# A change to a kernel

A Trainium2 kernel in Tile. Each change is traced through the code before it is run; then its result is given, and at the end why.

## The inputs

The reference program's inputs, by name, type and shape:

~~~text
L0_attn_x: float32 [1, 2048, 512]
L0_attn_Wq: float32 [2048, 512]
L0_attn_Wk: float32 [512, 512]
L0_attn_Wv: float32 [512, 512]
L0_attn_Wo: float32 [512, 2048]
L0_ffn_w_cls: float32 [64, 512]
L0_ffn_bias: float32 [64]
L0_ffn_w_gate_up: float32 [32, 512, 512]
L0_ffn_w_down: float32 [32, 256, 512]
~~~

## The kernel

This version passes the check below.

~~~python
from contextlib import ExitStack
import concourse.bass as bass
import concourse.tile as tile
from concourse import mybir
from concourse.bass import ts
from concourse.masks import make_identity
from concourse._compat import with_exitstack
F32 = mybir.dt.float32
I32 = mybir.dt.int32
BF16 = mybir.dt.bfloat16
AF = mybir.ActivationFunctionType
ALU = mybir.AluOpType
AX = mybir.AxisListType
PSUM = bass.MemoryType.PSUM
DRAM = bass.MemoryType.DRAM
P = 128
S = 2048
D = 512
H = 16
G = 4
R = H // G
HD = 128
SB = 512
NSB = S // SB
NC = SB // P
KD = D // P
E = 32
EZ = 64
TOPK = 8
CAP = 256
Q = 4
NQ = E // Q
SL = P // Q
C2 = SL + P
NCOL = NQ + 2 * E
FI = 256
NU = 10
AHEAD_W = 5
SCALE = 1.5
BIG = 16384.0
NONE = 4096
LISTED = S // P - 2
NS = P * NCOL
XW = D + E
XR = S + P
@with_exitstack
def linattn_moe(
    ctx: ExitStack,
    tc: tile.TileContext,
    x: bass.AP,
    wqT: bass.AP,
    wkT: bass.AP,
    wvT: bass.AP,
    woT: bass.AP,
    wcT: bass.AP,
    bias: bass.AP,
    wgu: bass.AP,
    wdn: bass.AP,
    cosT: bass.AP,
    sinT: bass.AP,
    out: bass.AP,
):
    nc = tc.nc
    dram = ctx.enter_context(tc.tile_pool(name="dram", bufs=1, space=DRAM))
    const = ctx.enter_context(tc.tile_pool(name="const", bufs=1))
    rows = dram.tile([XR, XW], F32, name="rows")
    acc = dram.tile([XR, D], F32, name="acc")
    slots = [dram.tile([NS, 1], I32, name=f"slots{k}") for k in range(TOPK)]
    recip = [[dram.tile([R, SL, P], F32, name=f"recip_{sb}_{g}") for g in range(G)] for sb in range(NSB)]
    ident = const.tile([P, P], F32, name="ident")
    make_identity(nc, ident)
    causal = const.tile([P, P], F32, name="causal")
    nc.gpsimd.memset(causal, 1.0)
    nc.gpsimd.affine_select(
        out=causal, in_=causal, compare_op=ALU.is_ge, fill=0.0, base=0,
        pattern=[[1, P]], channel_multiplier=-1,
    )
    before = const.tile([P, P], F32, name="before")
    nc.gpsimd.memset(before, 1.0)
    nc.gpsimd.affine_select(
        out=before, in_=before, compare_op=ALU.is_gt, fill=0.0, base=0,
        pattern=[[1, P]], channel_multiplier=-1,
    )
    ones = const.tile([P, P], F32, name="ones")
    nc.gpsimd.memset(ones, 1.0)
    pick = const.tile([P, NC, SL], F32, name="pick")
    nc.gpsimd.memset(pick, 0.0)
    for c in range(NC):
        nc.gpsimd.memset(pick[:, c, c : c + 1], 1.0)
    zend = const.tile([P, G], F32, name="zend")
    mhalf = const.tile([P, NC], F32, name="mhalf")
    nc.gpsimd.memset(mhalf, -0.5)
    off_e = const.tile([P, E], F32, name="off_e")
    nc.gpsimd.iota(off_e, pattern=[[-1, NQ], [-SL * NCOL, Q]], base=int(BIG), channel_multiplier=0,
                   allow_small_or_imprecise_dtypes=True)
    off_2 = const.tile([P, E], F32, name="off_2")
    nc.gpsimd.iota(off_2, pattern=[[1 - 2 * Q, NQ], [SL * NCOL - 2, Q]], base=SL * NCOL - NQ,
                   channel_multiplier=0, allow_small_or_imprecise_dtypes=True)
    places = const.tile([P, SL], F32, name="places")
    nc.gpsimd.iota(places, pattern=[[1, SL]], base=0, channel_multiplier=0,
                   allow_small_or_imprecise_dtypes=True)
    tok2 = const.tile([P, S // P, 2], BF16, name="tok2")
    nc.gpsimd.iota(tok2[:, :, 0], pattern=[[0, S // P]], base=0, channel_multiplier=1,
                   allow_small_or_imprecise_dtypes=True)
    nc.gpsimd.iota(tok2[:, :, 1], pattern=[[1, S // P]], base=-NONE // P, channel_multiplier=0,
                   allow_small_or_imprecise_dtypes=True)
    held = const.tile([P, NQ, 2], F32, name="held")
    nc.gpsimd.memset(held, 0.0)
    nobody_f = const.tile([P, NQ], F32, name="nobody_f")
    nc.gpsimd.iota(nobody_f, pattern=[[0, NQ]], base=S, channel_multiplier=1,
                   allow_small_or_imprecise_dtypes=True)
    bits = const.tile([P, E // 2], F32, name="bits")
    nc.gpsimd.memset(bits[:, 0:1], 1.0)
    for i in (1, 2, 4, 8):
        nc.gpsimd.tensor_scalar(bits[:, i : 2 * i], bits[:, :i], float(2 ** i), None, ALU.mult)
    mine = const.tile([P, Q], F32, name="mine")
    nc.gpsimd.memset(mine, 0.0)
    for j in range(Q):
        nc.gpsimd.memset(mine[ts(j, SL), j : j + 1], 1.0)
    tok = const.tile([P, S // P], I32, name="tok")
    nc.gpsimd.iota(tok, pattern=[[P, S // P]], base=0, channel_multiplier=1)
    nobody = const.tile([P, NCOL], I32, name="nobody")
    nc.gpsimd.iota(nobody, pattern=[[0, NCOL]], base=S, channel_multiplier=1)
    selcum = const.tile([P, E], F32, name="selcum")
    nc.gpsimd.memset(selcum, 0.0)
    bias_r = const.tile([P, EZ], F32, name="bias_r")
    wc = const.tile([P, KD, EZ], F32, name="wc")
    idx = const.tile([P, 2 * E], I32, name="idx")
    idx_8b = const.tile([P, TOPK, NQ], I32, name="idx_8b")
    idx_m_f = const.tile([P, NQ], F32, name="idx_m_f")
    ai_last = const.tile([P, TOPK], I32, name="ai_last")
    flags = const.tile([P, 4], I32, name="flags")
    slots_v = [t.rearrange("(p j) o -> p (j o)", p=P) for t in slots]
    units = ctx.enter_context(tc.tile_pool(name="units", bufs=NU))
    weights = {}
    more_units = []
    def load_pair(i):
        home = units if i % 5 < 3 else more_units[0]
        tag = "unit" if home is units else "more"
        for e in (2 * i, 2 * i + 1):
            gu = home.tile([P, KD, 2, FI // P, P], F32, tag=tag, name=f"gu_{e}")
            nc.sync.dma_start(out=gu.rearrange("p k a c f -> p k (a c f)"),
                              in_=wgu[e].rearrange("(k p) f -> p k f", p=P))
            weights[e] = gu
        dn = home.tile([P, 2, FI // P, D], F32, tag=tag, name=f"dn_{i}")
        for j in range(2):
            nc.sync.dma_start(out=dn[:, j], in_=wdn[2 * i + j].rearrange("(k p) f -> p k f", p=P))
            weights[2 * i + j] = weights[2 * i + j], dn[:, j]
    def list_further(ch, ai):
        for k in range(TOPK):
            nc.gpsimd.indirect_dma_start(
                out=slots[k][:, :],
                out_offset=bass.IndirectOffsetOnAxis(ap=ai[:, k : k + 1], axis=0),
                in_=tok[:, ch : ch + 1],
                in_offset=None,
                bounds_check=NS - 1,
                oob_is_err=False,
            )
    with ExitStack() as ph:
        wts = ph.enter_context(tc.tile_pool(name="wts", bufs=1))
        blk = ph.enter_context(tc.tile_pool(name="blk", bufs=2))
        xnp = ph.enter_context(tc.tile_pool(name="xnp", bufs=1))
        qkp = ph.enter_context(tc.tile_pool(name="qkp", bufs=2))
        zp = ph.enter_context(tc.tile_pool(name="zp", bufs=1))
        rdp = ph.enter_context(tc.tile_pool(name="rdp", bufs=NC))
        rowp = ph.enter_context(tc.tile_pool(name="rowp", bufs=NC))
        vap = ph.enter_context(tc.tile_pool(name="vap", bufs=NC))
        otp = ph.enter_context(tc.tile_pool(name="otp", bufs=G))
        stp = ph.enter_context(tc.tile_pool(name="stp", bufs=2))
        tmp = ph.enter_context(tc.tile_pool(name="tmp", bufs=2))
        sml = ph.enter_context(tc.tile_pool(name="sml", bufs=2))
        p_tr = ph.enter_context(tc.tile_pool(name="p_tr", bufs=2, space=PSUM))
        p_pj = ph.enter_context(tc.tile_pool(name="p_pj", bufs=2, space=PSUM))
        p_sc = ph.enter_context(tc.tile_pool(name="p_sc", bufs=1, space=PSUM))
        p_o = ph.enter_context(tc.tile_pool(name="p_o", bufs=2, space=PSUM))
        p_ms = ph.enter_context(tc.tile_pool(name="p_ms", bufs=1, space=PSUM))
        def load_row(ch, use):
            t = rowp.tile([P, D], F32, tag="row", name=f"x{use}_{ch}")
            nc.sync.dma_start(out=t, in_=x[ts(ch, P), :])
            return t
        def load_block(sb):
            xs = [load_row(sb * NC + c, "n") for c in range(NC)]
            if sb == 0:
                first_weights()
            cs = blk.tile([P, SB], F32, tag="cs", name=f"cs_{sb}")
            nc.sync.dma_start(out=cs, in_=cosT[:, ts(sb, SB)])
            sn = blk.tile([P, SB], F32, tag="sn", name=f"sn_{sb}")
            nc.sync.dma_start(out=sn, in_=sinT[:, ts(sb, SB)])
            return xs, cs, sn
        wk = units.tile([P, KD, G * HD], F32, tag="unit", name="wk")
        wv = units.tile([P, KD, G * HD], F32, tag="unit", name="wv")
        wq = [units.tile([P, KD, R * HD], F32, tag="unit", name=f"wq_{g}") for g in range(G)]
        wo = [units.tile([P, R, D], F32, tag="unit", name=f"wo_{g}") for g in range(G)]
        def first_weights():
            nc.sync.dma_start(out=wk, in_=wkT.rearrange("(k p) o -> p k o", p=P))
            nc.sync.dma_start(out=wq[0], in_=wqT[:, ts(0, R * HD)].rearrange("(k p) o -> p k o", p=P))
        blocks = {0: load_block(0)}
        nc.sync.dma_start(out=wv, in_=wvT.rearrange("(k p) o -> p k o", p=P))
        for g in range(1, G):
            nc.sync.dma_start(out=wq[g], in_=wqT[:, ts(g, R * HD)].rearrange("(k p) o -> p k o", p=P))
        for g in range(G):
            nc.sync.dma_start(out=wo[g], in_=woT[ts(g, R * HD), :].rearrange("(h p) o -> p h o", p=P))
        nc.sync.dma_start(out=wc, in_=wcT.rearrange("(k p) o -> p k o", p=P))
        nc.sync.dma_start(out=bias_r, in_=bias.to_broadcast([P, EZ]))
        def rstd_of(var, n, name):
            v = sml.tile([P, n], F32, tag=f"lnv{n}", name=f"lnv_{name}")
            nc.vector.tensor_scalar(v, var, 1e-5, None, ALU.add)
            r = sml.tile([P, n], F32, tag=f"lnr{n}", name=f"lnr_{name}")
            rstd_of.last = nc.gpsimd.tensor_tensor(r, v, mhalf[:, :n], ALU.pow)
            return r
        def norm_block(sb):
            xs, _, _ = blocks[sb]
            mv = sml.tile([P, NC, 2], F32, tag="mv4", name=f"mv_{sb}")
            for c in range(NC):
                st = sml.tile([P, 6], F32, tag="st", name=f"st_{sb}_{c}")
                nc.vector.bn_stats(st, xs[c])
                nc.vector.bn_aggr(mv[:, c, :], st)
            rstd = rstd_of(mv[:, :, 1], NC, f"{sb}")
            xT = xnp.tile([P, KD, SB], F32, tag="xT", name=f"xT_{sb}")
            for c in range(NC):
                xn = xs[c]
                nc.vector.tensor_scalar(
                    xn, xn, mv[:, c, 0:1], rstd[:, c : c + 1], ALU.subtract, ALU.mult
                )
                pt = p_tr.tile([P, KD, P], F32, tag="tr", name=f"pxt_{sb}_{c}")
                for k in range(KD):
                    nc.tensor.transpose(pt[:, k, :], xn[:, ts(k, P)], ident)
                nc.scalar.copy(xT[:, :, ts(c, P)], pt)
            return xT
        def values(sb, c, xT):
            pv = p_pj.tile([P, G, HD], F32, tag="pj", name=f"pv_{sb}_{c}")
            pvf = pv.rearrange("p g d -> p (g d)")
            for k in range(KD):
                nc.tensor.matmul(pvf, lhsT=xT[:, k, ts(c, P)], rhs=wv[:, k, :],
                                 start=(k == 0), stop=(k == KD - 1))
            va = vap.tile([P, G, HD], F32, tag="va", name=f"va_{sb}_{c}")
            nc.scalar.copy(va, pv)
            return va
        def rope_feature(dst, ps, sb, name):
            _, cs, sn = blocks[sb]
            b = tmp.tile([P, SB], F32, tag="rb", name=f"rb_{name}")
            hh = HD // 2
            nc.vector.tensor_tensor(dst, ps, cs, ALU.mult)
            nc.vector.tensor_tensor(b[:hh], ps[hh:], sn[hh:], ALU.mult)
            nc.vector.tensor_tensor(b[hh:], ps[:hh], sn[:hh], ALU.mult)
            nc.vector.tensor_tensor(dst, dst, b, ALU.add)
            nc.vector.tensor_scalar(b, dst, 0.0, None, ALU.min)
            nc.scalar.activation(b, b, AF.Exp)
            nc.vector.scalar_tensor_tensor(dst, dst, 0.0, b, ALU.max, ALU.add)
        def project(sb, g, xT):
            kT = qkp.tile([P, SB], F32, tag="kT", name=f"kT_{sb}_{g}")
            pk = p_pj.tile([P, SB], F32, tag="pj", name=f"pk_{sb}_{g}")
            for k in range(KD):
                nc.tensor.matmul(pk, lhsT=wk[:, k, ts(g, HD)], rhs=xT[:, k, :],
                                 start=(k == 0), stop=(k == KD - 1))
            rope_feature(kT, pk, sb, f"k{sb}_{g}")
            zT = zp.tile([P, SB], F32, tag="zT", name=f"zT_{sb}_{g}")
            nc.vector.tensor_tensor_scan(zT, ones[:, 0:1].to_broadcast([P, SB]), kT,
                                         zend[:, g : g + 1] if sb else 0.0, ALU.mult, ALU.add)
            if sb < NSB - 1:
                nc.scalar.copy(zend[:, g : g + 1], zT[:, SB - 1 :])
            qT = qkp.tile([P, R, SB], F32, tag="qT", name=f"qT_{sb}_{g}")
            for r in range(R):
                pq = p_pj.tile([P, SB], F32, tag="pj", name=f"pq_{sb}_{g}_{r}")
                for k in range(KD):
                    nc.tensor.matmul(pq, lhsT=wq[g][:, k, ts(r, HD)], rhs=xT[:, k, :],
                                     start=(k == 0), stop=(k == KD - 1))
                rope_feature(qT[:, r, :], pq, sb, f"q{sb}_{g}_{r}")
            pd = p_tr.tile([P, P], F32, tag="tr", name=f"pd_{sb}_{g}")
            for c in range(NC):
                cc = ts(c, P)
                qz = tmp.tile([P, R, P], F32, tag="qz", name=f"qz_{sb}_{g}_{c}")
                nc.vector.tensor_tensor(qz, qT[:, :, cc], zT[:, cc].unsqueeze(1).to_broadcast([P, R, P]),
                                        ALU.mult)
                for r in range(R):
                    nc.tensor.matmul(pd[ts(r, SL)], lhsT=pick[:, c, :], rhs=qz[:, r, :],
                                     start=(c == 0), stop=(c == NC - 1))
            rd = sml.tile([P, P], F32, tag="rd", name=f"rd_{sb}_{g}")
            nc.vector.tensor_scalar(rd, pd, 1e-6, None, ALU.add)
            nc.vector.reciprocal(rd, rd)
            nc.sync.dma_start(out=recip[sb][g].rearrange("r m t -> (r m) t"), in_=rd)
            rds = []
            for c in range(NC):
                t = rdp.tile([P, R, P], F32, tag="rds", name=f"rds_{sb}_{g}_{c}")
                nc.sync.dma_start(out=t, in_=recip[sb][g][:, c, :].unsqueeze(0).to_broadcast([P, R, P]))
                rds.append(t)
            return kT, qT, rds
        state = [None] * G
        def attend(sb, g, c, proj, va, oT):
            kT, qT, rds = proj
            n = f"{sb}_{g}_{c}"
            cc = ts(c, P)
            psc = p_sc.tile([P, R, P], F32, tag="sc", name=f"psc_{n}")
            nc.tensor.matmul(psc, lhsT=kT[:, cc], rhs=qT[:, :, cc], start=True, stop=True)
            at = tmp.tile([P, R, P], F32, tag="at", name=f"at_{n}")
            nc.vector.tensor_tensor(at, psc, causal.unsqueeze(1).to_broadcast([P, R, P]), ALU.mult)
            old = state[g]
            po = p_o.tile([P, R, P], F32, tag="o", name=f"po_{n}")
            if old is not None:
                nc.tensor.matmul(po, lhsT=old, rhs=qT[:, :, cc], start=True, stop=False)
            nc.tensor.matmul(po, lhsT=va[:, g, :], rhs=at, start=(old is None), stop=True)
            nc.vector.tensor_tensor(oT[:, :, cc], po, rds[c], ALU.mult)
            if sb < NSB - 1 or c < NC - 1:
                pk = p_tr.tile([P, HD], F32, tag="tr", name=f"pk_{n}")
                nc.tensor.transpose(pk, kT[:, cc], ident)
                kk = tmp.tile([P, HD], F32, tag="kk", name=f"kk_{n}")
                nc.scalar.copy(kk, pk)
                pst = p_ms.tile([P, HD], F32, tag="ms", name=f"pst_{n}")
                nc.tensor.matmul(pst, lhsT=kk, rhs=va[:, g, :], start=True, stop=True)
                new = stp.tile([P, HD], F32, tag=f"st{g}", name=f"state_{n}")
                if old is None:
                    nc.vector.tensor_copy(new, pst)
                else:
                    nc.vector.tensor_tensor(new, pst, old, ALU.add)
                state[g] = new
        def output(sb, c, oTs, between=None):
            ch = sb * NC + c
            x1 = load_row(ch, "1")
            px = p_pj.tile([P, D], F32, tag="pj", name=f"px_{ch}")
            for h in range(H):
                if between is not None and h == H // 2:
                    between()
                nc.tensor.matmul(px, lhsT=oTs[h // R][:, h % R, ts(c, P)], rhs=wo[h // R][:, h % R, :],
                                 start=(h == 0), stop=(h == H - 1))
            nc.vector.tensor_tensor(x1, px, x1, ALU.add)
            nc.scalar.dma_start(out=acc[ts(ch, P), :], in_=x1)
            st = sml.tile([P, 6], F32, tag="st", name=f"st2_{ch}")
            nc.vector.bn_stats(st, x1)
            mv = sml.tile([P, 2], F32, tag="mv", name=f"mv2_{ch}")
            nc.vector.bn_aggr(mv, st)
            rstd = rstd_of(mv[:, 1:2], 1, f"2_{ch}")
            xw = tmp.tile([P, XW], F32, tag="xw", name=f"xw_{ch}")
            nc.vector.tensor_scalar(xw[:, :D], x1, mv[:, 0:1], rstd, ALU.subtract, ALU.mult)
            return xw
        def route(ch, xw):
            pt = p_tr.tile([P, KD, P], F32, tag="tr", name=f"prt_{ch}")
            for k in range(KD):
                nc.tensor.transpose(pt[:, k, :], xw[:, ts(k, P)], ident)
            xrT = tmp.tile([P, KD, P], F32, tag="qz", name=f"xrT_{ch}")
            nc.scalar.copy(xrT, pt)
            pl = p_ms.tile([P, EZ], F32, tag="ms", name=f"pl_{ch}")
            for k in range(KD):
                nc.tensor.matmul(pl, lhsT=xrT[:, k, :], rhs=wc[:, k, :],
                                 start=(k == 0), stop=(k == KD - 1))
            nmx = sml.tile([P, 1], F32, tag="nmx", name=f"nmx_{ch}")
            nc.vector.tensor_reduce(nmx, pl, AX.X, ALU.max, negate=True)
            sc = sml.tile([P, EZ], F32, tag="scr", name=f"scr_{ch}")
            nc.scalar.activation(sc, pl, AF.Exp, bias=nmx)
            sm = sml.tile([P, 1], F32, tag="sm", name=f"sm_{ch}")
            nc.vector.tensor_reduce(sm, sc, AX.X, ALU.add)
            nc.vector.reciprocal(sm, sm)
            nc.vector.tensor_scalar(sc, sc, sm, None, ALU.mult)
            sb_ = sml.tile([P, EZ], F32, tag="sbias", name=f"sbias_{ch}")
            nc.vector.tensor_tensor(sb_, sc, bias_r, ALU.add)
            t8 = sml.tile([P, TOPK], F32, tag="t8", name=f"t8_{ch}")
            nc.vector.max(out=t8, in_=sb_)
            rest = sml.tile([P, EZ], F32, tag="rest", name=f"rest_{ch}")
            nc.vector.match_replace(out=rest, in_to_replace=t8, in_values=sb_, imm_value=-3.0e38)
            sel = sml.tile([P, EZ], F32, tag="sel", name=f"sel_{ch}")
            nc.vector.tensor_tensor(sel, sb_, rest, ALU.not_equal)
            nc.vector.tensor_tensor(sc, sc, sel, ALU.mult)
            ws = sml.tile([P, 1], F32, tag="ws", name=f"ws_{ch}")
            nc.vector.tensor_reduce(ws, sc, AX.X, ALU.add)
            nc.vector.tensor_scalar(ws, ws, 1e-20, None, ALU.add)
            nc.vector.reciprocal(ws, ws)
            nc.vector.tensor_scalar(sc, sc, ws, SCALE, ALU.mult, ALU.mult)
            wz = sml.tile([P, 1], F32, tag="wz", name=f"wz_{ch}")
            nc.vector.tensor_reduce(wz, sc[:, E:], AX.X, ALU.add)
            nc.vector.tensor_scalar(wz, wz, 1.0, None, ALU.add)
            nc.vector.tensor_scalar(xw[:, D:], sc[:, :E], wz, None, ALU.mult)
            nc.scalar.dma_start(out=rows[ts(ch, P), :], in_=xw)
            pp = p_ms.tile([P, E], F32, tag="ms", name=f"pp_{ch}")
            nc.tensor.matmul(pp, lhsT=before, rhs=sel[:, :E], start=True, stop=False)
            nc.tensor.matmul(pp, lhsT=ones, rhs=selcum, start=False, stop=True)
            nc.vector.tensor_tensor(selcum, selcum, sel[:, :E], ALU.add)
            pos = sml.tile([P, E], F32, tag="pos", name=f"pos_{ch}")
            nc.vector.tensor_copy(pos, pp)
            if ch >= LISTED:
                free = sml.tile([P, E], F32, tag="hi", name=f"free_{ch}")
                nc.vector.tensor_scalar(free, sel[:, :E], -float(NONE), float(NONE), ALU.mult, ALU.add)
                nc.vector.tensor_tensor(free, pos, free, ALU.add)
                here = tmp.tile([P, E, SL], BF16, tag="rb", name=f"here_{ch}")
                ph_ = p_ms.tile([P, NQ, 2], F32, tag="ms", name=f"ph_{ch}")
                for i in range(2):
                    es = slice(i * E // 2, (i + 1) * E // 2)
                    nc.vector.tensor_tensor(here[:, es],
                                            free[:, es].unsqueeze(2).to_broadcast([P, E // 2, SL]),
                                            places.unsqueeze(1).to_broadcast([P, E // 2, SL]), ALU.is_equal)
                    for q in range(i * NQ // 2, (i + 1) * NQ // 2):
                        nc.tensor.matmul(ph_[:, q, :],
                                         lhsT=here[:, Q * q : Q * (q + 1), :].rearrange("p e s -> p (e s)"),
                                         rhs=tok2[:, ch, :], start=True, stop=True)
                nc.vector.tensor_tensor(held, held, ph_, ALU.add)
            hi = sml.tile([P, E], F32, tag="hi", name=f"hi_{ch}")
            nc.vector.tensor_scalar(hi, pos, float(C2), float(P * NCOL - 1), ALU.is_ge, ALU.mult)
            mi = sml.tile([P, E], F32, tag="mi", name=f"mi_{ch}")
            nc.vector.scalar_tensor_tensor(mi, pos, float(SL), off_2, ALU.is_ge, ALU.mult)
            ad = sml.tile([P, E], F32, tag="ad", name=f"ad_{ch}")
            nc.vector.scalar_tensor_tensor(ad, pos, -float(NCOL), off_e, ALU.mult, ALU.add)
            nc.vector.tensor_tensor(hi, hi, mi, ALU.add)
            nc.vector.tensor_tensor(ad, ad, hi, ALU.add)
            ok = sml.tile([P, E], F32, tag="ok", name=f"ok_{ch}")
            nc.vector.scalar_tensor_tensor(ok, pos, float(CAP), sel[:, :E], ALU.is_lt, ALU.mult)
            nc.vector.tensor_tensor(ad, ad, ok, ALU.mult)
            a8 = sml.tile([P, TOPK], F32, tag="a8", name=f"a8_{ch}")
            nc.vector.max(out=a8, in_=ad)
            ai = ai_last
            if ch < S // P - 1:
                ai = sml.tile([P, TOPK], I32, tag="ai", name=f"ai_{ch}")
            nc.vector.tensor_scalar(ai, a8, -1.0, BIG, ALU.mult, ALU.add)
            return ch, ai
        def route_and_list(ch, xw):
            list_further(*route(ch, xw))
        xTs = {0: norm_block(0)}
        for t in slots_v:
            nc.gpsimd.dma_start(out=t, in_=nobody)
        zeros = tmp.tile([P, XW], F32, tag="xw", name="zeros")
        nc.gpsimd.memset(zeros, 0.0)
        nc.gpsimd.dma_start(out=rows[S:XR, :], in_=zeros)
        nc.gpsimd.dma_start(out=acc[S:XR, :], in_=zeros[:, :D])
        projs = {(0, 0): project(0, 0, xTs[0])}
        oTs = {}
        waiting = []
        for sb in range(NSB):
            last = sb == NSB - 1
            if not last:
                blocks[sb + 1] = load_block(sb + 1)
            for g in range(G):
                if g == 0:
                    vas = [values(sb, c, xTs[sb]) for c in range(NC)]
                if g + 1 < G:
                    projs[sb, g + 1] = project(sb, g + 1, xTs[sb])
                elif not last:
                    xTs[sb + 1] = norm_block(sb + 1)
                    projs[sb + 1, 0] = project(sb + 1, 0, xTs[sb + 1])
                if last and g == G - 1:
                    for i in range(2):
                        load_pair(i)
                oT = otp.tile([P, R, SB], F32, tag="oT", name=f"oT_{sb}_{g}")
                oTs[sb, g] = oT
                for c in range(NC):
                    attend(sb, g, c, projs[sb, g], vas[c], oT)
                    if g == G - 1:
                        if c != 1 and waiting:
                            route_and_list(*waiting.pop(0))
                        if c >= 1:
                            waiting.append((sb * NC + c - 1,
                                            output(sb, c - 1, [oTs[sb, i] for i in range(G)])))
            listed = []
            if last:
                for k in range(TOPK):
                    nc.sync.dma_start(out=idx_8b[:, k, :], in_=slots_v[k][:, :NQ])
                idx_m = sml.tile([P, NQ], I32, tag="idx_m", name="idx_m", bufs=1)
                nc.vector.tensor_reduce(idx_m, idx_8b.rearrange("p k c -> p c k"), AX.X, ALU.min)
                nc.vector.tensor_copy(idx_m_f, idx_m)
            xw = output(sb, NC - 1, [oTs[sb, i] for i in range(G)],
                        (lambda: listed.append(route(*waiting.pop(0)))) if last else None)
            with tc.issue_after(rstd_of.last.ins):
                for one in listed:
                    list_further(*one)
            while waiting:
                route_and_list(*waiting.pop(0))
            if last:
                route(sb * NC + NC - 1, xw)
            else:
                waiting.append((sb * NC + NC - 1, xw))
        pc = p_ms.tile([P, E], F32, tag="ms", name="pc")
        nc.tensor.matmul(pc, lhsT=ones, rhs=selcum, start=True, stop=True)
        big = sml.tile([P, 2, 2, E // 2], F32, tag="big", name="big")
        for i, n in enumerate((SL, C2)):
            nc.vector.tensor_scalar(big[:, i].rearrange("p a b -> p (a b)"), pc, float(n) + 0.5, None,
                                    ALU.is_ge)
        bigf = big.rearrange("p i a b -> p (i a) b")
        nc.vector.tensor_tensor(bigf, bigf, bits.unsqueeze(1).to_broadcast([P, 4, E // 2]), ALU.mult)
        bsum = sml.tile([P, 4], F32, tag="bsum", name="bsum")
        nc.vector.tensor_reduce(bsum, bigf, AX.X, ALU.add)
        nc.vector.tensor_copy(flags, bsum)
    more_units.append(ctx.enter_context(tc.tile_pool(name="more", bufs=6)))
    xgp = ctx.enter_context(tc.tile_pool(name="xgp", bufs=1))
    xep = ctx.enter_context(tc.tile_pool(name="xep", bufs=2))
    yp = ctx.enter_context(tc.tile_pool(name="yp", bufs=4))
    q_tr = ctx.enter_context(tc.tile_pool(name="q_tr", bufs=2, space=PSUM))
    q_gu = ctx.enter_context(tc.tile_pool(name="q_gu", bufs=2, space=PSUM))
    q_ta = ctx.enter_context(tc.tile_pool(name="q_ta", bufs=2, space=PSUM))
    q_y = ctx.enter_context(tc.tile_pool(name="q_y", bufs=2, space=PSUM))
    NF = FI // P
    M2 = CAP - C2
    EARLY = 3
    FIRST = 2
    AHEAD = Q
    idx8 = xgp.tile([P, TOPK, 2 * E], I32, name="idx8")
    idx_f = xgp.tile([P, NQ], F32, name="idx_f")
    idx_b = xgp.tile([P, NQ], I32, name="idx_b")
    idx_s = xgp.tile([P, NQ], I32, name="idx_s")
    same = xgp.tile([P, NQ, P], F32, name="same")
    _, words = nc.values_load_multi_w_load_instructions(
        flags[0:1, :], min_val=0, max_val=65535,
        skip_runtime_bounds_check_because="a sum of 16 different powers of two below 2^16",
    )
    def more(i, e):
        return (words[2 * i + e // 16] >> (e % 16)) & 1
    xg_b = [xgp.tile([P, XW], F32, name=f"xg_b{i}") for i in range(NQ)]
    xg_o = [xgp.tile([P, XW], F32, name=f"xg_o{i}") for i in range(AHEAD + 1)]
    xg_t = [xgp.tile([P, XW], F32, name=f"xg_t{i}") for i in range(AHEAD + 1)]
    for t in xg_o + xg_t:
        nc.scalar.mul(t, ident[:, 0:1].to_broadcast([P, XW]), 0.0)
    nc.vector.scalar_tensor_tensor(idx_f, held[:, :, 1], float(P), held[:, :, 0], ALU.mult, ALU.add)
    nc.vector.scalar_tensor_tensor(idx_f, idx_f, float(NONE), idx_m_f, ALU.add, ALU.min)
    nc.vector.tensor_copy(idx_b, idx_f)
    def find_same():
        dup = xep.tile([P, NQ], F32, tag="dup", name="dup")
        for i in range(NQ // Q):
            pr = q_tr.tile([P, Q, P], F32, tag="tr", name=f"pr_{i}")
            for j in range(Q):
                q = i * Q + j
                nc.tensor.matmul(pr[:, j, :], lhsT=idx_f[:, q : q + 1].to_broadcast([P, P]), rhs=ident,
                                 start=True, stop=True)
            qs = slice(i * Q, (i + 1) * Q)
            nc.vector.tensor_tensor(same[:, qs, :], pr, idx_f[:, qs].unsqueeze(2).to_broadcast([P, Q, P]),
                                    ALU.is_equal)
            later = yp.tile([P, Q, P], F32, tag="z", name=f"later_{i}", bufs=2)
            nc.vector.tensor_tensor(later, same[:, qs, :], before.unsqueeze(1).to_broadcast([P, Q, P]),
                                    ALU.mult)
            nc.vector.tensor_reduce(dup[:, qs], later, AX.X, ALU.max)
        row = xep.tile([P, NQ], F32, tag="row", name="row")
        nc.vector.tensor_tensor(row, nobody_f, idx_f, ALU.subtract)
        nc.vector.tensor_tensor(row, row, dup, ALU.mult)
        nc.vector.tensor_tensor(row, row, idx_f, ALU.add)
        nc.vector.tensor_copy(idx_s, row)
    def column(e, i):
        return idx[:, 2 * e + i : 2 * e + i + 1]
    def gather(t, i, n):
        return nc.gpsimd.indirect_dma_start(
            out=t,
            out_offset=None,
            in_=rows[:, :],
            in_offset=bass.IndirectOffsetOnAxis(ap=i, axis=0),
            bounds_check=n - 1,
            oob_is_err=False,
        )
    def gather_over(e):
        with tc.If(more(0, e)):
            gather(xg_o[e % (AHEAD + 1)], column(e, 0), S)
            gather(xg_t[e % (AHEAD + 1)], column(e, 1), S)
    def scatter(y, i):
        nc.gpsimd.indirect_dma_start(
            out=acc[:, :],
            out_offset=bass.IndirectOffsetOnAxis(ap=i, axis=0),
            in_=y,
            in_offset=None,
            bounds_check=XR - 1,
            compute_op=ALU.add,
        )
    def transposed(n, xg, xeT, m):
        pt = q_tr.tile([P, KD, P], F32, tag="tr", name=f"pe_{n}")
        for k in range(KD):
            nc.tensor.transpose(pt[:, k, :], xg[:, ts(k, P)], ident)
        nc.vector.tensor_copy(xeT, pt[:, :, :m])
    def group_up(q):
        xg = xg_b[q]
        xeT = xep.tile([P, KD, P], F32, tag="xeT_b", name=f"xeT_b{q}")
        transposed(f"b{q}", xg, xeT, P)
        wg = xep.tile([P, Q], F32, tag="wg", name=f"wg_{q}")
        nc.vector.tensor_tensor(wg, xg[:, D + Q * q : D + Q * (q + 1)], mine, ALU.mult)
        w = xep.tile([P, 1], F32, tag="w", name=f"w_{q}")
        nc.vector.tensor_reduce(w, wg, AX.X, ALU.add)
        acts = []
        for c in range(NF):
            pu = q_gu.tile([P, 2, P], F32, tag="gu", name=f"pu_b{q}_{c}")
            for k in range(KD):
                for j in range(Q):
                    nc.tensor.matmul(pu[ts(j, SL)], lhsT=xeT[:, k, ts(j, SL)],
                                     rhs=weights[Q * q + j][0][:, k, :, c, :],
                                     start=(k == 0), stop=(k == KD - 1))
            act = xep.tile([P, P], F32, tag=f"act_b{c}", name=f"act_b{q}_{c}")
            nc.scalar.activation(act, pu[:, 0, :], AF.Silu)
            nc.vector.scalar_tensor_tensor(act, act, w, pu[:, 1, :], ALU.mult, ALU.mult)
            acts.append(act)
        return acts
    def group_down(q, acts):
        py = q_y.tile([P, D], F32, tag="y", name=f"py_b{q}")
        for c, act in enumerate(acts):
            pa = q_ta.tile([P, P], F32, tag="ta", name=f"pa_{q}_{c}")
            nc.tensor.transpose(pa, act, ident)
            aT = xep.tile([P, P], F32, tag="aT_b", name=f"aT_b{q}_{c}")
            nc.scalar.copy(aT, pa)
            for j in range(Q):
                nc.tensor.matmul(py[ts(j, SL), :], lhsT=aT[:, ts(j, SL)], rhs=weights[Q * q + j][1][:, c, :],
                                 start=(c == 0), stop=(c == NF - 1))
        y = yp.tile([P, D], F32, tag="y", name=f"y_b{q}")
        nc.vector.tensor_copy(y, py)
        ps = q_y.tile([P, D], F32, tag="y", name=f"ps_{q}")
        nc.tensor.matmul(ps, lhsT=same[:, q, :], rhs=y, start=True, stop=True)
        z = yp.tile([P, D], F32, tag="z", name=f"z_{q}", bufs=2)
        if q < NQ - 1:
            nc.scalar.copy(z, ps)
            scatter(z, idx_s[:, q : q + 1])
        else:
            nc.vector.tensor_tensor(z, ps, so_far, ALU.add)
            last = nc.gpsimd.indirect_dma_start(
                out=out,
                out_offset=bass.IndirectOffsetOnAxis(ap=idx_s[:, q : q + 1], axis=0),
                in_=z,
                in_offset=None,
                bounds_check=S - 1,
                oob_is_err=False,
            )
            tc.add_manual_dep(last.ins, copied.ins.name,
                              mybir.DependencyInfo(mybir.DependencyClass.Sync, mybir.DependencyReason.DATA),
                              reason="rows of the output are written after the copy")
    def over(e, parts):
        n = f"{e}_{len(parts)}"
        m = sum(k for _, k in parts)
        xeT = xep.tile([P, KD, P + M2], F32, tag="xeT", name=f"xeT_{n}")
        at = 0
        for i, (xg, k) in enumerate(parts):
            transposed(f"{n}_{i}", xg, xeT[:, :, at : at + k], k)
            at += k
        aTs = []
        for c in range(NF):
            pu = q_gu.tile([P, 2, P + M2], F32, tag="gu", name=f"pu_{n}_{c}")
            for a in range(2):
                for k in range(KD):
                    nc.tensor.matmul(pu[:, a, :m], lhsT=weights[e][0][:, k, a, c, :], rhs=xeT[:, k, :m],
                                     start=(k == 0), stop=(k == KD - 1))
            aT = xep.tile([P, P + M2], F32, tag=f"aT{c}", name=f"aT_{n}_{c}")
            nc.scalar.activation(aT[:, :m], pu[:, 0, :m], AF.Silu)
            nc.vector.tensor_tensor(aT[:, :m], aT[:, :m], pu[:, 1, :m], ALU.mult)
            aTs.append(aT)
        at = 0
        pys = []
        for i, (xg, k) in enumerate(parts):
            pys.append(q_y.tile([P, D], F32, tag="y", name=f"py_{n}_{i}"))
        for c in range(NF):
            at = 0
            for py, (xg, k) in zip(pys, parts):
                nc.tensor.matmul(py[:k, :], lhsT=aTs[c][:, at : at + k], rhs=weights[e][1][:, c, :],
                                 start=(c == 0), stop=(c == NF - 1))
                at += k
        for i, (py, (xg, k)) in enumerate(zip(pys, parts)):
            y = yp.tile([P, D], F32, tag="y", name=f"y_{n}_{i}")
            if i:
                nc.vector.tensor_scalar(y[:k], py[:k], xg[:k, D + e : D + e + 1], None, ALU.mult)
            else:
                nc.scalar.mul(y[:k], py[:k], xg[:k, D + e : D + e + 1])
            scatter(y[:k], column(e, i)[:k])
    for i in range(2, AHEAD_W):
        load_pair(i)
    for q in range(EARLY):
        g = gather(xg_b[q], idx_b[:, q : q + 1], XR)
    with tc.issue_after(g.ins):
        list_further(S // P - 1, ai_last)
        for q in range(EARLY, NQ):
            gather(xg_b[q], idx_b[:, q : q + 1], XR)
    ahead = group_up(0)
    find_same()
    for q in range(FIRST):
        group_down(q, ahead)
        ahead = group_up(q + 1) if q + 1 < FIRST else None
    for k in range(TOPK):
        nc.scalar.dma_start(out=idx8[:, k, :], in_=slots_v[k][:, NQ:])
    nc.vector.tensor_reduce(idx, idx8.rearrange("p k c -> p c k"), AX.X, ALU.min)
    for e in range(AHEAD):
        gather_over(e)
    for q in range(NQ):
        if q < NQ - 1:
            for e in range(Q * q, E if q == NQ - 2 else Q * (q + 1)):
                if e + AHEAD < E:
                    gather_over(e + AHEAD)
                one = xg_o[e % (AHEAD + 1)], P
                two = xg_t[e % (AHEAD + 1)], M2
                with tc.If(more(0, e)):
                    with tc.If(more(1, e)) as cond:
                        over(e, [one, two])
                    with cond.Else():
                        over(e, [one])
        else:
            so_far = xg_o[0][:, :D]
            nc.gpsimd.indirect_dma_start(
                out=so_far,
                out_offset=None,
                in_=acc[:, :],
                in_offset=bass.IndirectOffsetOnAxis(ap=idx_b[:, q : q + 1], axis=0),
                bounds_check=XR - 1,
                oob_is_err=False,
            )
            copied = nc.sync.dma_start(out=out, in_=acc[:S, :])
        if ahead:
            group_down(q, ahead)
        for i in range(2 * q, 2 * q + 2):
            if i + AHEAD_W < E // 2:
                load_pair(i + AHEAD_W)
        if FIRST <= q + 1 < NQ:
            ahead = group_up(q + 1)
def _rope_tables():
    import numpy as np
    inv = np.float32(1.0) / np.power(
        np.float32(10000.0), np.arange(0, HD, 2, dtype=np.float32) / np.float32(HD)
    )
    freqs = np.outer(inv.astype(np.float32), np.arange(S, dtype=np.float32))
    cos, sin = np.cos(freqs), np.sin(freqs)
    return (
        np.ascontiguousarray(np.concatenate([cos, cos], 0), dtype=np.float32),
        np.ascontiguousarray(np.concatenate([sin, -sin], 0), dtype=np.float32),
    )
def kernel(**inputs):
    import numpy as np
    import concourse.bacc as bacc
    from concourse.bass_utils import run_bass_kernel_spmd
    given = {name: np.asarray(a) for name, a in inputs.items()}
    cosT, sinT = _rope_tables()
    arrays = {
        "x": given["L0_attn_x"].reshape(S, D),
        "wqT": given["L0_attn_Wq"].T,
        "wkT": given["L0_attn_Wk"].T,
        "wvT": given["L0_attn_Wv"].T,
        "woT": given["L0_attn_Wo"].T,
        "wcT": given["L0_ffn_w_cls"].T,
        "bias": given["L0_ffn_bias"].reshape(1, EZ),
        "wgu": given["L0_ffn_w_gate_up"],
        "wdn": given["L0_ffn_w_down"],
        "cosT": cosT,
        "sinT": sinT,
    }
    arrays = {f"in_{name}_dram": np.ascontiguousarray(a) for name, a in arrays.items()}
    nc = bacc.Bacc("TRN2", target_bir_lowering=False, num_devices=1)
    args = [
        nc.dram_tensor(name, a.shape, mybir.dt.from_np(a.dtype), kind="ExternalInput").ap()
        for name, a in arrays.items()
    ]
    args.append(nc.dram_tensor("out_0_dram", (S, D), F32, kind="ExternalOutput").ap())
    with tile.TileContext(nc) as tc:
        linattn_moe(tc, *args)
    r = run_bass_kernel_spmd(nc, [arrays], core_ids=[0])
    return r.results[0]["out_0_dram"].reshape(1, S, D)
~~~

## The check

Each version is built for the chip and then run in the instruction-level simulator with its race detector on. The run must end, and the outputs must be finite and agree with the reference within bounds. A version can fail by a data race, a semaphore race, a deadlock, NaN or inf, wrong values, a read of memory that it has not written, or a refusal by the build. The simulator fills memory that was never written with NaN and refuses most reads of bytes that still belong to an earlier tile. Tile gives a tile its slot at its first write; tiles of one tag take their slots in the order in which the code first writes them, while other ready work may be reordered; a deadlock over slots is found when the kernel is built. The race detector takes semaphore waits and drains, with what follows from them, as order. Queue order serves between TensorE's matmuls and transposes, except in the row-tile case below; on another engine it does not order a compute instruction's write after an earlier compute instruction's read, whatever the distance. It also counts as data races, when nothing orders them, two engines on one PSUM bank and 32-partition quadrant, reads included; two matmuls from different row tiles of one tiling mode into one bank and quadrant; and two Pool instructions in which different Q7 cores both read or both write the same 16 partitions, the cores being counted from each operand's start partition. A wait on an engine's compute instruction covers its earlier compute instructions. Most reads of SBUF or PSUM bytes last written under another tensor's name are refused, padding included.

## Change 1, to the kernel above

~~~diff
--- before.py
+++ after.py
@@ -19,6 +19,7 @@
 H = 16
 G = 4
 R = H // G
+T = 64
 HD = 128
 SB = 512
 NSB = S // SB
@@ -69,12 +70,7 @@
     recip = [[dram.tile([R, SL, P], F32, name=f"recip_{sb}_{g}") for g in range(G)] for sb in range(NSB)]
     ident = const.tile([P, P], F32, name="ident")
     make_identity(nc, ident)
-    causal = const.tile([P, P], F32, name="causal")
-    nc.gpsimd.memset(causal, 1.0)
-    nc.gpsimd.affine_select(
-        out=causal, in_=causal, compare_op=ALU.is_ge, fill=0.0, base=0,
-        pattern=[[1, P]], channel_multiplier=-1,
-    )
+    causal = const.tile([P, T], F32, name="causal")
     before = const.tile([P, P], F32, name="before")
     nc.gpsimd.memset(before, 1.0)
     nc.gpsimd.affine_select(
@@ -169,7 +165,8 @@
         stp = ph.enter_context(tc.tile_pool(name="stp", bufs=2))
         tmp = ph.enter_context(tc.tile_pool(name="tmp", bufs=2))
         sml = ph.enter_context(tc.tile_pool(name="sml", bufs=2))
-        p_tr = ph.enter_context(tc.tile_pool(name="p_tr", bufs=2, space=PSUM))
+        p_tr = ph.enter_context(tc.tile_pool(name="p_tr", bufs=1, space=PSUM))
+        p_st = ph.enter_context(tc.tile_pool(name="p_st", bufs=1, space=PSUM))
         p_pj = ph.enter_context(tc.tile_pool(name="p_pj", bufs=2, space=PSUM))
         p_sc = ph.enter_context(tc.tile_pool(name="p_sc", bufs=1, space=PSUM))
         p_o = ph.enter_context(tc.tile_pool(name="p_o", bufs=2, space=PSUM))
@@ -194,6 +191,14 @@
         def first_weights():
             nc.sync.dma_start(out=wk, in_=wkT.rearrange("(k p) o -> p k o", p=P))
             nc.sync.dma_start(out=wq[0], in_=wqT[:, ts(0, R * HD)].rearrange("(k p) o -> p k o", p=P))
+        upto = tmp.tile([P, P], F32, tag="kk", name="upto")
+        nc.gpsimd.memset(upto, 1.0)
+        nc.gpsimd.affine_select(
+            out=upto, in_=upto, compare_op=ALU.is_ge, fill=0.0, base=0,
+            pattern=[[1, P]], channel_multiplier=-1,
+        )
+        for a in range(P // T):
+            nc.gpsimd.tensor_copy(causal[ts(a, T)], upto[ts(a, T), ts(a, T)])
         blocks = {0: load_block(0)}
         nc.sync.dma_start(out=wv, in_=wvT.rearrange("(k p) o -> p k o", p=P))
         for g in range(1, G):
@@ -244,8 +249,8 @@
             nc.vector.tensor_tensor(b[:hh], ps[hh:], sn[hh:], ALU.mult)
             nc.vector.tensor_tensor(b[hh:], ps[:hh], sn[:hh], ALU.mult)
             nc.vector.tensor_tensor(dst, dst, b, ALU.add)
-            nc.vector.tensor_scalar(b, dst, 0.0, None, ALU.min)
-            nc.scalar.activation(b, b, AF.Exp)
+            nc.scalar.activation(b, dst, AF.Relu, scale=-1.0)
+            nc.scalar.activation(b, b, AF.Exp, scale=-1.0)
             nc.vector.scalar_tensor_tensor(dst, dst, 0.0, b, ALU.max, ALU.add)
         def project(sb, g, xT):
             kT = qkp.tile([P, SB], F32, tag="kT", name=f"kT_{sb}_{g}")
@@ -266,7 +271,7 @@
                     nc.tensor.matmul(pq, lhsT=wq[g][:, k, ts(r, HD)], rhs=xT[:, k, :],
                                      start=(k == 0), stop=(k == KD - 1))
                 rope_feature(qT[:, r, :], pq, sb, f"q{sb}_{g}_{r}")
-            pd = p_tr.tile([P, P], F32, tag="tr", name=f"pd_{sb}_{g}")
+            pd = p_ms.tile([P, P], F32, tag="ms", name=f"pd_{sb}_{g}")
             for c in range(NC):
                 cc = ts(c, P)
                 qz = tmp.tile([P, R, P], F32, tag="qz", name=f"qz_{sb}_{g}_{c}")
@@ -275,7 +280,7 @@
                 for r in range(R):
                     nc.tensor.matmul(pd[ts(r, SL)], lhsT=pick[:, c, :], rhs=qz[:, r, :],
                                      start=(c == 0), stop=(c == NC - 1))
-            rd = sml.tile([P, P], F32, tag="rd", name=f"rd_{sb}_{g}")
+            rd = sml.tile([P, P], F32, tag="rd", name=f"rd_{sb}_{g}", bufs=1)
             nc.vector.tensor_scalar(rd, pd, 1e-6, None, ALU.add)
             nc.vector.reciprocal(rd, rd)
             nc.sync.dma_start(out=recip[sb][g].rearrange("r m t -> (r m) t"), in_=rd)
@@ -290,29 +295,40 @@
             kT, qT, rds = proj
             n = f"{sb}_{g}_{c}"
             cc = ts(c, P)
-            psc = p_sc.tile([P, R, P], F32, tag="sc", name=f"psc_{n}")
-            nc.tensor.matmul(psc, lhsT=kT[:, cc], rhs=qT[:, :, cc], start=True, stop=True)
-            at = tmp.tile([P, R, P], F32, tag="at", name=f"at_{n}")
-            nc.vector.tensor_tensor(at, psc, causal.unsqueeze(1).to_broadcast([P, R, P]), ALU.mult)
+            halves = range(P // T)
+            half = [slice(c * P + a * T, c * P + (a + 1) * T) for a in halves]
+            psk = p_sc.tile([P, (R * T + HD)], F32, tag="sc", name=f"psk_{n}")
+            psc = psk[:, : R * T].rearrange("p (r t) -> p r t", r=R)
+            for a in halves:
+                nc.tensor.matmul(psc[ts(a, T)], lhsT=kT[:, half[a]], rhs=qT[:, :, half[a]],
+                                 start=True, stop=True)
+            nc.tensor.transpose(psk[:, R * T :], kT[:, cc], ident)
+            at = tmp.tile([P, R, T], F32, tag="at", name=f"at_{n}")
+            nc.vector.tensor_tensor(at, psc, causal.unsqueeze(1).to_broadcast([P, R, T]), ALU.mult)
+            kk = tmp.tile([P, HD], F32, tag="kk", name=f"kk_{n}")
+            nc.scalar.copy(kk, psk[:, R * T :])
+            po = p_o.tile([P, P // T, R, T], F32, tag="o", name=f"po_{n}")
             old = state[g]
-            po = p_o.tile([P, R, P], F32, tag="o", name=f"po_{n}")
             if old is not None:
-                nc.tensor.matmul(po, lhsT=old, rhs=qT[:, :, cc], start=True, stop=False)
-            nc.tensor.matmul(po, lhsT=va[:, g, :], rhs=at, start=(old is None), stop=True)
-            nc.vector.tensor_tensor(oT[:, :, cc], po, rds[c], ALU.mult)
-            if sb < NSB - 1 or c < NC - 1:
-                pk = p_tr.tile([P, HD], F32, tag="tr", name=f"pk_{n}")
-                nc.tensor.transpose(pk, kT[:, cc], ident)
-                kk = tmp.tile([P, HD], F32, tag="kk", name=f"kk_{n}")
-                nc.scalar.copy(kk, pk)
-                pst = p_ms.tile([P, HD], F32, tag="ms", name=f"pst_{n}")
-                nc.tensor.matmul(pst, lhsT=kk, rhs=va[:, g, :], start=True, stop=True)
-                new = stp.tile([P, HD], F32, tag=f"st{g}", name=f"state_{n}")
-                if old is None:
-                    nc.vector.tensor_copy(new, pst)
-                else:
-                    nc.vector.tensor_tensor(new, pst, old, ALU.add)
-                state[g] = new
+                nc.tensor.matmul(po[:, 0], lhsT=old[:, 1], rhs=qT[:, :, half[0]], start=True, stop=False)
+            n_new = 2 if sb < NSB - 1 or c < NC - 1 else 1
+            pst = p_st.tile([P, 2, HD], F32, tag="pst", name=f"pst_{n}")
+            for a in range(n_new):
+                to = slice(0, (a + 1) * T)
+                nc.tensor.matmul(pst[:, a], lhsT=kk[to], rhs=va[to, g, :], start=True, stop=True)
+            new = stp.tile([P, 2, HD], F32, tag=f"st{g}", name=f"state_{n}")
+            if old is None:
+                nc.vector.tensor_copy(new, pst)
+            else:
+                nc.vector.tensor_tensor(new[:, :n_new], pst[:, :n_new],
+                                        old[:, 1:].to_broadcast([P, n_new, HD]), ALU.add)
+            state[g] = new
+            nc.tensor.matmul(po[:, 1], lhsT=new[:, 0], rhs=qT[:, :, half[1]], start=(old is None), stop=False)
+            for a in halves:
+                nc.tensor.matmul(po[:, a], lhsT=va[ts(a, T), g, :], rhs=at[ts(a, T)],
+                                 start=False, stop=(a == 1))
+            nc.vector.tensor_tensor(oT[:, :, cc].rearrange("p r (a t) -> p a r t", a=P // T), po,
+                                    rds[c].rearrange("p r (a t) -> p a r t", a=P // T), ALU.mult)
         def output(sb, c, oTs, between=None):
             ch = sb * NC + c
             x1 = load_row(ch, "1")
~~~

### Trace

1. The diff, hunk by hunk.
 - `T = 64`: a new constant.
 - `causal` shrinks to [P, 64], and its memset and select leave.
 - PSUM: `p_tr` goes from 2 bufs to 1; `p_st` is new with 1.
 - `upto` in `tmp`, tag `kk`, is built on Pool and copied into `causal`.
 - `rope_feature`: the vector min becomes Relu with scale -1, then Exp with scale -1.
 - `pd` moves from tag `tr` to pool `p_ms`, tag `ms`.
 - `rd` gets bufs=1.
 - `attend`: scores in two 64-token halves, the transpose in the score bank, a state tile [P, 2, HD], `po` as [P, 2, R, T], and new matmuls contracting over 64 partitions.

2. PSUM count. `p_tr` 1, `p_st` 1, `p_pj` 2, `p_sc` 1, `p_o` 2, `p_ms` 1 make 8 banks. `psk` has 4·64+128 = 384 fp32 and `pst` 256. `po` has 2·4·64 = 512 fp32, exactly one bank. All fit.

3. SBUF. States take 4 tags × 2 × 1024 = 8192 bytes, up 4096; `at` is down 2048, `rd` down 512, `causal` down 256. The net is +1280, so the total needs adding up.
 - const, small tiles rounded to 32 bytes: 5376. units: 81920.
 - blk 8192, xnp 8192, qkp 20480, zp 2048, rdp 8192, rowp 8192, vap 8192, otp 32768, stp 8192.
 - tmp: rb 4096, qz 4096, at 2048, kk 1024, xw 4352, together 15616.
 - sml: fifteen small tags 960, `idx_m` 32, `rd` 512, four 256-byte tags 2048, five 128-byte tags 1280, `big` 512, together 5344.
 The sum is 212704. The Trainium skill's SBUF page gives about 208 KiB usable. That leaves very little, tight but inside.

4. Mask. `upto[i, j]` is 1 where j - i >= 0. For a=0, `causal[0:64]` gets `upto[0:64, 0:64]`; for a=1, `causal[64:128]` gets `upto[64:128, 64:128]`. Both are the local key<=query triangle, and all 128 partitions of `causal` are written before `at`. On Pool the a=1 copy starts at partition 64, so its cores differ from those of the full-width select. It reads the select's output, a tracked read-after-write that Tile gives a wait. The two copies touch disjoint partitions. `upto` takes the first `kk` slot; the later `kk` tiles wait for its release, which needs only those copies.

5. Feature map. relu(-x) = -min(x, 0), and Exp with scale -1 gives exp(min(x, 0)). `dst` is read by ScalarE after VectorE's add, and `b` is fully overwritten. The values equal the old ones.

6. `pd` in `ms`. Its readers are inside `project`: `tensor_scalar(rd, pd, ...)`. `pl`, `pp`, `ph_` and `pc` share the tag in program order, and each is consumed before the next is written. With one `tr` slot, `pt` is read by its `scalar.copy` before the next tile. No use holds one tile of either tag while requiring another. `rd` is freed by its store to `recip`, which depends on nothing later. No cycle appears.

7. Scores. For sb=0, g=0, c=0: a=0 uses tokens 0..63 and writes partitions 0..63 of the bank, columns 0..255; a=1 uses tokens 64..127 and writes partitions 64..127. Both contract over all 128 partitions, so these are column tiles, in different quadrants. The transpose then writes columns 256..383 of all quadrants; nothing in the bank accumulates, so cleared bits cost nothing. VectorE reads `psc` and ScalarE reads `psk[:, R * T :]` in the same bank. Would that collide? Tile serialises two engines on one bank of a tensor, so the pair is ordered.

8. State arithmetic. `pst[:, 0]` contracts over `kk[0:64]`, `pst[:, 1]` over all 128. At the first chunk, `new` is a copy of both. In a middle chunk, `old[:, 1:]` of shape [P, 1, HD] is broadcast to two, giving the state through the first half and through the whole chunk. In the last chunk (sb=3, c=3) n_new=1, and only `new[:, :1]` is written and only `new[:, 0]` read. The two `pst` matmuls contract over 64 and 128 rows, different tiling modes, so the same-mode rule does not apply to them. No unwritten bytes are read.

9. Written-bits in `po`. First chunk: `po[:, 1]` has start=True and clears the bank's bits; then a=0 with start=False finds clear bits on `po[:, 0]` and overwrites, and a=1 adds to `po[:, 1]`. Later chunks: `po[:, 0]` starts from `old[:, 1]`, `po[:, 1]` finds clear bits and overwrites, and both halves then accumulate. In issue order the numbers are right.

10. Does issue order hold for the last two matmuls? The lines are `for a in halves: nc.tensor.matmul(po[:, a], lhsT=va[ts(a, T), g, :], rhs=at[ts(a, T)], start=False, ...)`.
 - a=0: the operands start at partition 0 and span 64 rows, row tile 0, all 128 output partitions, fp32 columns 0..255 of the bank.
 - a=1: the operands start at partition 64 and span 64 rows, row tile 64, all 128 output partitions, columns 256..511 of the same bank.
 The mode is the same, 64 rows by 128 columns, and so are bank and quadrants. The Trainium skill's PSUM page says different row tiles may not access one bank at the same time, and that such a pair raises a collision. Queue order does not serve across row tiles.

11. Could something else order that pair? Both read the same `at`, written by one vector instruction, and the same `va`. Nothing stands between them that a=1 waits on and that itself waits for a=0. The outputs are disjoint columns of one tile, so no data dependency arises, and pairs of TensorE matmuls get queue order only. The only VectorE reader of `po` comes after both. The pair is unordered in the first chunk and in every one of the 64 `attend` calls.

12. The neighbouring full-height matmul `po[:, 1]` from `new[:, 0]` uses all rows and so is in another mode. It does not stand between the two half-height ones.

13. Weighing. Space fits narrowly, PSUM is exactly full, values and bits work out, and slots free in order. The fault met is the pair of half-height matmuls from row tiles 0 and 64 into the one `po` bank. It is present on every schedule from the first chunk. The forecast is that the build succeeds and the race detector reports a PSUM conflict between two TensorE writes. The narrow SBUF margin is the main alternative.

Verdict before the run: it fails with a data race (chance of passing: 6 in 100).

### Result

The version failed with a data race.

~~~text
PsumBankConflict: PSUM bank conflict (core 0): PE WRITE(po_0_0_0_561) and the earlier PE WRITE(po_0_0_0_561) both use PSUM bank 5, partitions 0-31, and nothing orders them: the earlier instruction is PE instruction #103 and engine PE is only synchronized with PE instructions through #100. PSUM collision: two Tensor Engine matmuls from different row tiles (stationary operands at SBUF partitions 0 and 64, tiling mode 64x128) write the same PSUM bank quadrant (partitions 0-127 and 0-127) without ordering. The PE array runs different row tiles of one tiling mode concurrently; on trn2 this is NRT error 1004 (PSUM_COLLISION) at 4 or more fp32 columns per matmul and silently wrong sums at 1-2 columns.
Prior Instruction I-568 :  PE Matmult out=[dt.float32@po_0_0_0_561_set:[[512, 128], [1, 256]]] in=[dt.float32@at_0_0_0_557_set:[[256, 64], [1, 256]], dt.float32@va_0_0_422_set:[[512, 64], [1, 128]]] start_tensor_calc=False stop_tensor_calc=False tile_size=(64, 128) tile_position=(0, 0) 
Current Instruction I-569 :  PE Matmult out=[dt.float32@po_0_0_0_561_set+256:[[512, 128], [1, 256]]] in=[dt.float32@at_0_0_0_557_set+16384:[[256, 64], [1, 256]], dt.float32@va_0_0_422_set+32768:[[512, 64], [1, 128]]] start_tensor_calc=False stop_tensor_calc=True tile_size=(64, 128) tile_position=(64, 0)  update:S[PE_49]++1
~~~

## Trying a fix

Step 10 found this: I-568 and I-569 are its a=0 and a=1 matmuls, at tile positions (0, 0) and (64, 0) in mode 64x128, both in `po_0_0_0_561`, bank 5. Each row tile needs its own bank; the two `p_o` slots already supply two without adding PSUM.

~~~diff
--- before.py
+++ after.py
@@ -308,8 +308,8 @@
             kk = tmp.tile([P, HD], F32, tag="kk", name=f"kk_{n}")
             nc.scalar.copy(kk, psk[:, R * T :])
-            po = p_o.tile([P, P // T, R, T], F32, tag="o", name=f"po_{n}")
+            po = [p_o.tile([P, R, T], F32, tag="o", name=f"po_{n}_{a}") for a in halves]
             old = state[g]
             if old is not None:
-                nc.tensor.matmul(po[:, 0], lhsT=old[:, 1], rhs=qT[:, :, half[0]], start=True, stop=False)
+                nc.tensor.matmul(po[0], lhsT=old[:, 1], rhs=qT[:, :, half[0]], start=True, stop=False)
             n_new = 2 if sb < NSB - 1 or c < NC - 1 else 1
             pst = p_st.tile([P, 2, HD], F32, tag="pst", name=f"pst_{n}")
@@ -324,10 +324,10 @@
                                         old[:, 1:].to_broadcast([P, n_new, HD]), ALU.add)
             state[g] = new
-            nc.tensor.matmul(po[:, 1], lhsT=new[:, 0], rhs=qT[:, :, half[1]], start=(old is None), stop=False)
+            nc.tensor.matmul(po[1], lhsT=new[:, 0], rhs=qT[:, :, half[1]], start=True, stop=False)
             for a in halves:
-                nc.tensor.matmul(po[:, a], lhsT=va[ts(a, T), g, :], rhs=at[ts(a, T)],
-                                 start=False, stop=(a == 1))
-            nc.vector.tensor_tensor(oT[:, :, cc].rearrange("p r (a t) -> p a r t", a=P // T), po,
-                                    rds[c].rearrange("p r (a t) -> p a r t", a=P // T), ALU.mult)
+                nc.tensor.matmul(po[a], lhsT=va[ts(a, T), g, :], rhs=at[ts(a, T)],
+                                 start=(a == 0 and old is None), stop=True)
+            for a in halves:
+                nc.vector.tensor_tensor(oT[:, :, half[a]], po[a], rds[c][:, :, ts(a, T)], ALU.mult)
         def output(sb, c, oTs, between=None):
             ch = sb * NC + c
~~~

Two simultaneously live tiles occupy different banks, so the row tiles no longer meet. PSUM stays at 8 banks and SBUF is unchanged. Each bank now needs its own start: `po[1]` always starts with `new`, while `po[0]` starts with `old`, or with `va` at the first chunk. A chunk takes both slots, which only the preceding chunk's reads must free, so no cycle appears. A hidden fault later in the run is the main remaining risk. Chance of passing: 87 in 100.

The patched version passed the check.

The run bears out the forecast: with one bank per half, the conflict is gone and no second fault showed. The patch cures the fault, though it was not run on a chip. It gives up the second `po` buffer across chunks and adds one vector instruction per `attend` call. "Each row tile needs its own bank" is too absolute: the message says "without ordering", so a real wait between the two writes would also serve.

## Why change 1 failed

The deciding rule is in the message and on the Trainium skill's PSUM page: different row tiles of one mode may not write one bank and quadrant at the same time, and queue order does not separate them. Before the change, the value matmul contracted over all 128 partitions, so no row tiles existed. A chip would meet the fault too: the page reports error 1004 for such pairs from 4 fp32 columns up, and these matmuls write 256.

The trace in hindsight. The forecast was right, and steps 10 and 11 decided it; the 64 calls recount as 4·4·4. The SBUF parts of step 3 recount to 212704, which is just inside about 208 KiB, and step 2's eight banks recount as well. The build went through, which settles the doubt over space. The failing run stopped in the first chunk. The patched version ran to the end with right values, which bears out the mask, feature map and state lines that it left alone. It does not test step 9's bits in a shared bank, since each half now has its own start. One line of step 4 is too wide: `tmp` has two `kk` slots, so the first later `kk` tile takes the other slot and does not wait for the release of `upto`; this changes nothing in the result.

To carry over. When a contraction is split by partition halves, list each matmul's operand start partition and its destination bank and quadrants. Keep two different row tiles of one mode from writing one bank and quadrant, or put a wait or an explicit drain between them, even where their columns are disjoint.
